# A change to a kernel

A Trainium2 kernel in raw Bass. Each change is traced through the code before it is run; then its result is given, and at the end why.

## The inputs

From the reference program:

~~~python
kernel_name = 'mk_seq_postln_d1_jaxref_r8_51399b'
_drawn_inputs = setup_inputs
def setup_inputs(seed: int=0):
    np.random.seed(seed)
    _w = jnp.asarray
    def _L0_attn_setup():
        import jax, jax.numpy as jnp
        import numpy as np
        import math
        B, S, D_IN, D_KQ, D_OUT = (4, 256, 128, 128, 128)
        key = jax.random.key(seed)
        ks = jax.random.split(key, 7)
        sc = 0.02
        return {'x': jax.random.normal(ks[0], (B, S, D_IN), jnp.float32), 'Wq': jax.random.normal(ks[1], (D_KQ, D_IN), jnp.float32) * sc, 'bq': jax.random.normal(ks[2], (D_KQ,), jnp.float32) * sc, 'Wk': jax.random.normal(ks[3], (D_KQ, D_IN), jnp.float32) * sc, 'bk': jax.random.normal(ks[4], (D_KQ,), jnp.float32) * sc, 'Wv': jax.random.normal(ks[5], (D_OUT, D_IN), jnp.float32) * sc, 'bv': jax.random.normal(ks[6], (D_OUT,), jnp.float32) * sc}
    _L0_attn_in = _L0_attn_setup()
    def _L0_ffn_setup():
        import jax, jax.numpy as jnp
        import numpy as np
        DIM = 128
        INTER = 128
        N_EXPERTS = 8
        TOPK = 2
        N_SHARED = 2
        key = jax.random.key(seed)
        ks = jax.random.split(key, 10)
        s = 0.02
        return {'x': jax.random.normal(ks[0], (4, 256, DIM), dtype=jnp.float32), 'gate_w': jax.random.normal(ks[1], (N_EXPERTS, DIM), dtype=jnp.float32) * s, 'gate_bias': jax.random.normal(ks[2], (N_EXPERTS,), dtype=jnp.float32) * s, 'w1': jax.random.normal(ks[3], (N_EXPERTS, INTER, DIM), dtype=jnp.float32) * s, 'w3': jax.random.normal(ks[4], (N_EXPERTS, INTER, DIM), dtype=jnp.float32) * s, 'w2': jax.random.normal(ks[5], (N_EXPERTS, DIM, INTER), dtype=jnp.float32) * s, 'sw1': jax.random.normal(ks[6], (N_SHARED * INTER, DIM), dtype=jnp.float32) * s, 'sw3': jax.random.normal(ks[7], (N_SHARED * INTER, DIM), dtype=jnp.float32) * s, 'sw2': jax.random.normal(ks[8], (DIM, N_SHARED * INTER), dtype=jnp.float32) * s}
    _L0_ffn_in = _L0_ffn_setup()
    _d = {'L0_attn_x': _L0_attn_in['x'], 'L0_attn_Wq': _L0_attn_in['Wq'], 'L0_attn_bq': _L0_attn_in['bq'], 'L0_attn_Wk': _L0_attn_in['Wk'], 'L0_attn_bk': _L0_attn_in['bk'], 'L0_attn_Wv': _L0_attn_in['Wv'], 'L0_attn_bv': _L0_attn_in['bv'], 'L0_ffn_gate_w': _L0_ffn_in['gate_w'], 'L0_ffn_gate_bias': _L0_ffn_in['gate_bias'], 'L0_ffn_w1': _L0_ffn_in['w1'], 'L0_ffn_w3': _L0_ffn_in['w3'], 'L0_ffn_w2': _L0_ffn_in['w2'], 'L0_ffn_sw1': _L0_ffn_in['sw1'], 'L0_ffn_sw3': _L0_ffn_in['sw3'], 'L0_ffn_sw2': _L0_ffn_in['sw2']}
    _x0 = _d['L0_attn_x']
    _d['L0_attn_x'] = jax.random.normal(jax.random.fold_in(jax.random.key(seed), 1), (2, 1024, 128), dtype=_x0.dtype)
    del _x0
    return _d
def setup_inputs(seed=0):
    import zlib
    import numpy as np
    out = dict(_drawn_inputs(seed))
    spreads = {}
    factors = {'L0_attn_Wq': 8.0,
     'L0_attn_bq': 8.0,
     'L0_attn_Wk': 8.0,
     'L0_attn_bk': 8.0,
     'L0_attn_Wv': 2.923,
     'L0_ffn_gate_w': 8.0,
     'L0_ffn_gate_bias': 8.0,
     'L0_ffn_w1': 8.0,
     'L0_ffn_w3': 8.0,
     'L0_ffn_w2': 8.0,
     'L0_ffn_sw1': 6.944,
     'L0_ffn_sw3': 6.895,
     'L0_ffn_sw2': 6.903}
    for name, (base, spread) in spreads.items():
        noise = np.random.default_rng([zlib.crc32(name.encode()), seed]).standard_normal(out[name].shape)
        drawn = base * np.exp(spread * noise) if base else spread * noise
        out[name] = jnp.asarray(drawn.astype(out[name].dtype))
    for name, factor in factors.items():
        out[name] = (out[name] * factor).astype(out[name].dtype)
    return out
~~~

## The kernel

This version passes the check below. Parts that the changes do not touch are left out, as marked.

~~~python
import concourse.bass as bass
from concourse import mybir
from contextlib import ExitStack
def attention_moe_block(nc, x, xT_in, w_att, cols_in, rows_in, w1T_in, w3T_in, w2T_in, out):
    f32, f32r, bf16 = mybir.dt.float32, mybir.dt.float32r, mybir.dt.bfloat16
    u32, i32 = mybir.dt.uint32, mybir.dt.int32
    ALU, ACT, AX = mybir.AluOpType, mybir.ActivationFunctionType, mybir.AxisListType
    B, S, D = x.shape
    P = 128
    C = 512
    CT = C // P
    ST = S // P
    NT = B * ST
    NCH = B * S // C
    E = cols_in.shape[1] - 2
    NE = w1T_in.shape[1] // P
    SH = NE - E
    TOPK = 2
    SCALE = float(D) ** -0.5
# ... lines 20 to 22 left out
    assert D == P and S == 2 * C and B == 2 and SH == 2
    MORE = (TOPK * S - 1) // P
    TILES = E + MORE
    FG = E // CT
    MG = -(-MORE // CT)
    RG = FG + MG
    RING = 7
    WRING = 6
    YRING = 3
    REGION = E * S + P
    ZEROS = 4
    GROUPS = [[(j0, min(j0 + CT, i + 1)) for j0 in range(0, i + 1, CT)] for i in range(ST)]
    G0 = [sum(len(g) for g in GROUPS[:i]) for i in range(ST + 1)]
# ... lines 36 to 42 stand in the diff
        return GPS * (g // ST) + G0[g % ST] + k
    M_USES = ["q01", "v01", "k10", "q10", "v10", "x1T0", "logits0", "k11", "q11", "rank0", "v11", "x1T1",
              "logits1", "rank1", "x1T2", "logits2", "rank2", "x1T3", "logits3", "rank3"]
    M = {name: n for n, name in enumerate(M_USES)}
    STEPS = ([("s", 0, s) for s in range(SH)] + [("r", n, 0) for n in range(B * RG)]
             + [("s", f, s) for f in (1, 2, 3) for s in range(SH)])
    STEP_OF = {(kind, n, s): j for j, (kind, n, s) in enumerate(STEPS)}
    Z_USES = [("s", 0)] + [("r", n) for n in range(B * RG)] + [("s", f) for f in (1, 2, 3)]
    Z = {use: n for n, use in enumerate(Z_USES)}
    def tiles_of(n):
        return CT if n % RG < FG else min(CT, MORE - CT * (n % RG - FG))
    def more_no(n):
        b, k = divmod(n, RG)
        return MG * b + k - FG if k >= FG else None
    def group_no(m):
        return RG * (m // MG) + FG + m % MG
    def x_loads(n):
        return sum(1 if more_no(k) is None else tiles_of(k) for k in range(n % RING, n + 1, RING))
    def w_loads(m):
        return sum(tiles_of(group_no(k)) for k in range(m % WRING, m + 1, WRING))
# ... lines 63 to 65 left out
    with ExitStack() as ctx:
        def sb(name, shape, dt=f32):
            return ctx.enter_context(nc.sbuf_tensor(name, shape, dt))
        def sem(name):
            return ctx.enter_context(nc.semaphore(name))
# ... lines 71 to 86 left out
        bv, gb = rows[:, 0:D], rows[:, D:D + E]
# ... lines 88 to 91 left out
        xs = sb("xs", [P, NT, D])
# ... lines 93 to 106 left out
        stats = sb("stats", [P, NT, 6])
        mv1 = sb("mv1", [P, NT, 2])
        mv2 = sb("mv2", [P, NT, 2])
        ve1 = sb("ve1", [P, NT])
        ve2 = sb("ve2", [P, NT])
        rstd1 = sb("rstd1", [P, NT])
        rstd2 = sb("rstd2", [P, NT])
        lmax = sb("lmax", [P, CT])
        cent = sb("cent", [P, NCH, CT, E])
        expo = sb("expo", [P, NCH, CT, E])
# ... lines 117 to 122 left out
        chosen = sb("chosen", [P, NCH, TOPK, CT, E])
        any16 = sb("any16", [P, NCH, CT, E], bf16)
        picked = sb("picked", [P, TOPK, CT, E])
        gates = sb("gates", [P, NCH, TOPK, CT])
# ... lines 127 to 133 stand in the diff
        past = sb("past", [P, MORE, E])
        past_n = sb("past_n", [P, MORE, E])
        tile_e = sb("tile_e", [P, MORE])
        tile_0 = sb("tile_0", [P, MORE])
        tile_in = sb("tile_in", [P, MORE])
        table = sb("table", [P, B, 2, MORE], i32)
        skip = sb("skip", [P, B, E])
        rank = sb("rank", [P, CT, E])
# ... lines 142 to 144 left out
        x_in = sb("x_in", [P, RING, CT, D])
        w_in = sb("w_in", [P, WRING, CT, 3 * P])
        xsT = sb("xsT", [P, 2, C])
        silu = sb("silu", [P, 2, C])
        h = sb("h", [P, 4, C])
        y_out = sb("y_out", [P, YRING, CT, D])
# ... lines 151 to 157 stand in the diff
        ps_t = ctx.enter_context(nc.psum_tensor("ps_t", [P, 2, C], f32))
        ps_z = ctx.enter_context(nc.psum_tensor("ps_z", [P, C], f32))
        ps_m = ctx.enter_context(nc.psum_tensor("ps_m", [P, C], f32))
        consts_ready, warm_ready = sem("consts_ready"), sem("warm_ready")
# ... lines 162 to 167 stand in the diff
        kq_made, kq_ready, v_made, v_ready = sem("kq_made"), sem("kq_ready"), sem("v_made"), sem("v_ready")
        m_made, m_free = sem("m_made"), sem("m_free")
        scores_ready, negmax_ready, probs_ready = sem("scores_ready"), sem("negmax_ready"), sem("probs_ready")
        pT_made, pT_by_act, pT_by_dve = sem("pT_made"), sem("pT_by_act"), sem("pT_by_dve")
        z_made, rinv_ready, y1_ready = sem("z_made"), sem("rinv_ready"), sem("y1_ready")
        stats1_ready, mv1_ready = sem("stats1_ready"), sem("mv1_ready")
        var1_ready, rstd1_ready, x1_ready = sem("var1_ready"), sem("rstd1_ready"), sem("x1_ready")
        x1T_ready, x1T_hi_ready, x1T_lo_ready = sem("x1T_ready"), sem("x1T_hi_ready"), sem("x1T_lo_ready")
        expo_ready, any_ready = sem("expo_ready"), sem("any_ready")
        slots_ready, table_ready, rows_y_ready = sem("slots_ready"), sem("table_ready"), sem("rows_y_ready")
        zeros_ready, xs_cleared = sem("zeros_ready"), [sem(f"xs_cleared{b}") for b in range(B)]
        scattered = [sem(f"scattered{b}") for b in range(B)]
        x_loaded = [sem(f"x_loaded{k}") for k in range(RING)]
        w_loaded = [sem(f"w_loaded{k}") for k in range(WRING)]
        xsT_made, xsT_ready = sem("xsT_made"), sem("xsT_ready")
        a_made, b_made, silu_ready, h_ready = sem("a_made"), sem("b_made"), sem("silu_ready"), sem("h_ready")
        ffn_made, z_free = sem("ffn_made"), sem("z_free")
        y_out_ready = sem("y_out_ready")
        y_stored = [sem(f"y_stored{k}") for k in range(YRING)]
        gathered = [[sem(f"gathered{f}{k}") for k in range(2)] for f in range(NCH)]
        y2_ready = sem("y2_ready")
        var2_ready, rstd2_ready, o_ready, stored = sem("var2_ready"), sem("rstd2_ready"), sem("o_ready"), sem("stored")
        block = ctx.enter_context(nc.Block())
        @block.sync
        def _(sp):
            sp.dma_start(xT[:, 0:C], xT_in[:, 0:C]).then_inc(ld_xT[0], 16)
            sp.dma_start(xT[:, C:S], xT_in[:, C:S]).then_inc(ld_xT[1], 16)
            sp.dma_start(xs[:, :, :], x.rearrange("b (t p) d -> p (b t) d", p=P)).then_inc(ld_x, 16)
# ... lines 196 to 216 left out
            def load_w(m):
                if m >= WRING:
                    sp.wait_ge(ffn_made, Z["r", group_no(m - WRING)] + 1)
                for t, e in enumerate(entries(group_no(m), 1, E - 1)):
                    sp.dma_start(w_in[:, m % WRING, t, :],
                                 w_all[bass.ds(e, 1)].rearrange("e p c -> p (e c)")).then_inc(w_loaded[m % WRING], 16)
            def load_x(n):
                if n >= RING:
                    sp.wait_ge(xsT_made, n - RING + 1)
                rows_in = xs_dram[n // RG]
                if more_no(n) is None:
                    e0 = CT * (n % RG)
# ... lines 229 to 234 left out
            def store(f, part=0, parts=1):
                sp.wait_ge(o_ready, f + part + 1)
                t0, t1 = CT * f + CT // parts * part, CT * f + CT // parts * (part + 1)
                sp.dma_start(out.rearrange("b (t p) d -> p (b t) d", p=P)[:, t0:t1, :], o[:, t0:t1, :]
                             ).then_inc(stored, 16)
# ... lines 240 to 250 stand in the diff
            store(NCH - 1, 1, 2)
            sp.wait_ge(stored, 16 * (NCH + 1))
        @block.gpsimd
        def _(pool):
            steps = [0]
            def link(ins):
                steps[0] += 1
                ins.then_inc(pool_step, 1)
                pool.wait_ge(pool_step, steps[0])
            link(nc.gpsimd.memset(ident[:, :], 0.0))
            nc.gpsimd.affine_select(out=ident[:, :], in_=ident[:, :], compare_op=ALU.not_equal, fill=1.0,
                                    base=0, pattern=[[-1, P]], channel_multiplier=1).then_inc(consts_ready, 1)
            link(nc.gpsimd.memset(ident16[:, :], 0.0))
            nc.gpsimd.affine_select(out=ident16[:, :], in_=ident16[:, :], compare_op=ALU.not_equal, fill=1.0,
                                    base=0, pattern=[[-1, P]], channel_multiplier=1).then_inc(consts_ready, 1)
            link(nc.gpsimd.memset(mask16[:, :], 0.0))
            nc.gpsimd.affine_select(out=mask16[:, :], in_=mask16[:, :], compare_op=ALU.is_ge, fill=MASKED,
                                    base=0, pattern=[[-1, P]], channel_multiplier=1).then_inc(consts_ready, 1)
            link(nc.gpsimd.memset(minus_half[:, :], -0.5))
# ... lines 270 to 275 left out
                nc.gpsimd.tensor_tensor(rstd1[:, g:g + 1], ve1[:, g:g + 1], minus_half[:, 0:1],
                                        ALU.pow).then_inc(rstd1_ready, 1)
            def rstd2_tiles(k, t0, t1):
# ... lines 279 to 284 stand in the diff
                    pool.wait_ge(xs_cleared[f // 2], 16)
                for k in range(TOPK):
                    nc.gpsimd.indirect_dma_start(
                        xs_dram[f // 2], bass.IndirectOffsetOnAxis(slots[:, f, k, t:t + 1], 0),
                        x1[:, CT * f + t, :], None).then_inc(scattered[f // 2], 16)
            def gather(f, t):
                if t == 0:
                    b = f // 2
                    pool.wait_ge(rows_y_ready, f + 1)
                    for k in range(YRING):
                        pool.wait_ge(y_stored[k], 16 * len(range(k, RG * (b + 1), YRING)))
# ... lines 296 to 301 left out
            link(nc.gpsimd.memset(before16[:, :], 0.0))
            link(nc.gpsimd.affine_select(out=before16[:, :], in_=before16[:, :], compare_op=ALU.is_ge, fill=1.0,
# ... lines 304 to 310 left out
            link(nc.gpsimd.memset(upto[:, :, :], 1.0))
            nc.gpsimd.affine_select(out=upto[:, :, :], in_=upto[:, :, :], compare_op=ALU.is_ge, fill=0.0,
                                    base=0, pattern=[[1, E], [-1, E]], channel_multiplier=0).then_inc(consts_ready, 1)
            for n in range(2):
# ... lines 315 to 326 stand in the diff
            for f in (0, 1, 2):
                for t in range(CT):
                    gather(f, t)
# ... lines 330 to 337 left out
            rstd2_tiles(4, 3 * CT + 2, NT)
        @block.scalar
        def _(act):
            act.dma_start(watt[:, :], w_att).then_inc(ld_watt, 16)
            act.dma_start(cols[:, :], cols_in).then_inc(ld_cols, 16)
            act.dma_start(rows[:, :], rows_in.partition_broadcast(P)).then_inc(ld_rows, 16)
# ... lines 344 to 350 left out
            def kq_later(b, n):
                m = M["kq"[n % 2] + f"{b}{n // 2}"]
                act.wait_ge(m_made, m + 1)
                kq_out(b, n, ps_m[:, :]).then_inc(m_free, 1)
            def exp(g):
                act.wait_ge(negmax_ready, g + 1)
                if g >= 2:
                    act.wait_ge(pT_made, group_of(g - 2, len(GROUPS[(g - 2) % ST])))
                w = (g % ST + 1) * P
                nc.scalar.activation(probs[:, g % 2, 0:w], ps_s[:, g % 2, 0:w], ACT.Exp,
                                     bias=negmax[:, g:g + 1], accum_out=rowsum[:, g:g + 1]).then_inc(probs_ready, 1)
            def pT_out(g):
                for k, (j0, j1) in enumerate(GROUPS[g % ST]):
                    n = group_of(g, k)
                    if not by_act(n):
# ... lines 366 to 371 stand in the diff
            def x1T_high(f):
                act.wait_ge(m_free, M[f"x1T{f}"] + 1)
                nc.scalar.copy(x1T_hi[:, f], x1T[:, f]).then_inc(x1T_hi_ready, 1)
            def router_exp(f):
                act.wait_ge(m_free, M[f"logits{f}"] + 1)
                nc.scalar.activation(expo[:, f], cent[:, f], ACT.Exp).then_inc(expo_ready, 1)
            def xsT_out(n):
                w = P * tiles_of(n)
                act.wait_ge(xsT_made, n + 1)
                if n >= 2:
                    act.wait_ge(b_made, STEP_OF["r", n - 2, 0] + 1)
                nc.scalar.copy(xsT[:, n % 2, 0:w], ps_t[:, n % 2, 0:w]).then_inc(xsT_ready, 1)
            def silu_step(j):
                w = C if STEPS[j][0] == "s" else P * tiles_of(STEPS[j][1])
# ... lines 386 to 388 left out
                nc.scalar.activation(silu[:, j % 2, 0:w], ps_s[:, j % 2, 0:w], ACT.Silu).then_inc(silu_ready, 1)
            def y_group_out(n):
                act.wait_ge(ffn_made, Z["r", n] + 1)
                if n >= YRING:
                    act.wait_ge(y_stored[n % YRING], 16 * (n // YRING))
                w = tiles_of(n)
                nc.scalar.copy(y_out[:, n % YRING, 0:w, :].rearrange("p t d -> p (t d)"),
                               ps_z[:, 0:P * w]).then_inc(z_free, 1)
            def y_store(n):
                b, k = divmod(n, RG)
                w = tiles_of(n)
                act.wait_ge(z_free, Z["r", n] + 1)
# ... lines 401 to 413 stand in the diff
                    kq_first(2, ps_z[:, :])
                if g == 1:
                    kq_later(0, 3)
                if g == 3:
# ... lines 418 to 458 stand in the diff
            def link(ins):
                steps[0] += 1
                ins.then_inc(dve_step, 1)
                dve.wait_ge(dve_step, steps[0])
            def row_max(g):
                dve.wait_ge(scores_ready, g + 1)
                nc.vector.tensor_reduce(negmax[:, g:g + 1], ps_s[:, g % 2, 0:(g % ST + 1) * P], AX.X, ALU.max,
                                        negate=True).then_inc(negmax_ready, 1)
            def pT_out(g):
                for k, (j0, j1) in enumerate(GROUPS[g % ST]):
# ... lines 469 to 474 left out
            def v_out(b, c, src):
                t0 = ST * b + CT * c
                return nc.vector.tensor_tensor(v[:, t0:t0 + CT, :], src.rearrange("p (t d) -> p t d", d=D),
                                               bv.unsqueeze(1).to_broadcast([P, CT, D]), ALU.add)
            def v_later(b, c):
                dve.wait_ge(m_made, M[f"v{b}{c}"] + 1)
                v_out(b, c, ps_m[:, :]).then_inc(m_free, 1)
            def norm1_rinv(g):
                dve.wait_ge(probs_ready, g + 1)
                nc.vector.reciprocal(rinv[:, g:g + 1], rowsum[:, g:g + 1]).then_inc(rinv_ready, 1)
            def norm1_sum(g):
# ... lines 486 to 491 stand in the diff
                                               xs[:, g, :], ALU.mult, ALU.add).then_inc(y1_ready, 1)
            def norm1_stats(g):
# ... lines 494 to 498 left out
            def norm1_var(g):
                dve.wait_ge(mv1_ready, g + 1)
                nc.vector.tensor_scalar(ve1[:, g:g + 1], mv1[:, g, 1:2], EPS, None, ALU.add).then_inc(var1_ready, 1)
# ... lines 502 to 509 left out
            def router_centre(f):
                dve.wait_ge(m_made, M[f"logits{f}"] + 1)
                lg = ps_m[:, 0:CT * E].rearrange("p (t e) -> p t e", e=E)
                link(nc.vector.tensor_reduce(lmax[:, :], lg, AX.X, ALU.max))
                nc.vector.tensor_tensor(cent[:, f], lg, lmax[:, :].unsqueeze(2).to_broadcast([P, CT, E]),
                                        ALU.subtract).then_inc(m_free, 1)
            def by_choice(ap):
                return ap.unsqueeze(1).to_broadcast([P, TOPK, CT, E])
            def router_top(f):
# ... lines 519 to 532 left out
                link(last)
                for k in range(TOPK):
                    last = nc.vector.tensor_tensor(chosen[:, f, k], expert_no[:, :, :],
                                                   topi[:, :, k:k + 1].to_broadcast([P, CT, E]), ALU.is_equal)
                link(last)
                nc.vector.tensor_tensor(any16[:, f], chosen[:, f, 0], chosen[:, f, 1], ALU.add).then_inc(any_ready, 1)
                link(nc.vector.tensor_tensor(picked[:, :, :, :], chosen[:, f], by_choice(score[:, :, :]), ALU.mult))
                link(nc.vector.tensor_reduce(gates[:, f], picked[:, :, :, :], AX.X, ALU.add))
            def router_slots(f):
                dve.wait_ge(m_made, M[f"rank{f}"] + 1)
                now = ps_m[:, 0:CT * E].rearrange("p (t e) -> p t e", e=E)
                ins = nc.vector.tensor_tensor(slot_no[:, f], now,
                                              region_no[:, :].unsqueeze(1).to_broadcast([P, CT, E]), ALU.add)
                if f % 2 == 0:
                    ins.then_inc(m_free, 1)
                    dve.wait_ge(m_free, M[f"rank{f}"] + 1)
                else:
                    link(ins)
# ... lines 551 to 562 stand in the diff
                link(nc.vector.tensor_tensor(past[:, :, :], tile_no[:, :].unsqueeze(2).to_broadcast([P, MORE, E]),
                                             tile_end[:, :].unsqueeze(1).to_broadcast([P, MORE, E]), ALU.is_ge))
                nc.vector.tensor_reduce(tile_e[:, :], past[:, :, :], AX.X, ALU.add)
                link(nc.vector.tensor_tensor(past_n[:, :, :], past[:, :, :],
                                             n_tiles[:, :].unsqueeze(1).to_broadcast([P, MORE, E]), ALU.mult))
                link(nc.vector.tensor_reduce(tile_0[:, :], past_n[:, :, :], AX.X, ALU.add))
                nc.vector.tensor_scalar(table[:, b, 1, :], tile_e[:, :], float(E - 1), None, ALU.min)
                link(nc.vector.tensor_tensor(tile_in[:, :], tile_no[:, :], tile_0[:, :], ALU.subtract))
                link(nc.vector.tensor_scalar(tile_in[:, :], tile_in[:, :], float(P), float(P), ALU.mult, ALU.add))
                link(nc.vector.scalar_tensor_tensor(tile_in[:, :], tile_e[:, :], float(S), tile_in[:, :],
                                                    ALU.mult, ALU.add))
                nc.vector.tensor_scalar(table[:, b, 0, :], tile_in[:, :], float(E * S), None,
                                        ALU.min).then_inc(table_ready, 1)
            def y_skip(b):
                link(nc.vector.tensor_tensor(skip[:, b, :], tile_end[:, :], n_tiles[:, :], ALU.subtract))
                link(nc.vector.scalar_tensor_tensor(skip[:, b, :], skip[:, b, :], float(P), skip_base[:, :],
                                                    ALU.mult, ALU.add))
            def y_rows(f):
                def by_tile(ap):
                    return ap.unsqueeze(1).to_broadcast([P, CT, E])
                nc.vector.tensor_tensor(row[:, :, :], slot_no[:, f], by_tile(row_base[:, :]), ALU.add)
                link(nc.vector.tensor_tensor(rank[:, :, :], slot_no[:, f], by_tile(region_no[:, :]), ALU.subtract))
                link(nc.vector.scalar_tensor_tensor(skipped[:, :, :], rank[:, :, :], float(P), by_tile(skip[:, f // 2, :]),
                                                    ALU.is_ge, ALU.mult))
                link(nc.vector.tensor_tensor(row[:, :, :], row[:, :, :], skipped[:, :, :], ALU.add))
                link(nc.vector.tensor_tensor(row_picked[:, :, :, :], chosen[:, f], by_choice(row[:, :, :]), ALU.mult))
                with nc.allow_low_precision("whole numbers below 2**24"):
                    nc.vector.tensor_reduce(rows_y[:, f], row_picked[:, :, :, :], AX.X, ALU.add).then_inc(rows_y_ready, 1)
            def h_step(j):
# ... lines 592 to 594 left out
                if j >= 4:
                    dve.wait_ge(ffn_made, Z[STEPS[j - 4][0:2]] + 1)
                nc.vector.tensor_tensor(h[:, j % 4, 0:w], silu[:, j % 2, 0:w], ps_s[:, j % 2, C:C + w],
                                        ALU.mult).then_inc(h_ready, 1)
            def shared_sum(f):
                dve.wait_ge(ffn_made, Z["s", f] + 1)
                nc.vector.tensor_tensor(y2[:, CT * f:CT * (f + 1), :], ps_z[:, :].rearrange("p (t d) -> p t d", d=D),
                                        x1[:, CT * f:CT * (f + 1), :], ALU.add).then_inc(z_free, 1)
# ... lines 603 to 612 left out
            def norm2_stats(f, t0=0, t1=CT):
# ... lines 614 to 619 left out
                link(last)
                nc.vector.tensor_scalar(ve2[:, g0:g1], mv2[:, g0:g1, 1], EPS, None, ALU.add).then_inc(var2_ready, 1)
# ... lines 622 to 630 left out
            nc.vector.memset(warm[:, :], 0.0).then_inc(warm_ready, 1)
# ... lines 632 to 635 left out
            nc.vector.tensor_scalar(bqk[:, 0:1], bqk[:, 0:1], SCALE, None, ALU.mult).then_inc(watt_ready, 1)
            row_max(0)
            dve.wait_ge(ld_rows, 16)
# ... lines 639 to 656 stand in the diff
                if g >= 1:
                    norm1_sum(g - 1)
# ... lines 659 to 680 stand in the diff
            norm1_sum(NT - 1)
            norm1_stats(NT - 1)
            norm1_mean(NT - 1)
            norm1_var(NT - 1)
            norm1_apply(NT - 2)
            router_slots(2)
            norm1_apply(NT - 1)
            for j in range(len(STEPS)):
                h_step(j)
# ... lines 690 to 703 stand in the diff
                    routed_sum(0)
                    norm2_stats(0)
                if STEPS[j] == ("s", 2, 0):
                    shared_sum(1)
                    routed_sum(1)
                    norm2_stats(1)
                if STEPS[j] == ("s", 3, 0):
                    shared_sum(2)
            shared_sum(3)
# ... lines 713 to 722 left out
            norm2_apply(4, 3 * CT + 2, NT)
        @block.tensor
        def _(pe):
# ... lines 726 to 736 left out
            def project_later(b, n):
                name = (["k", "q"][n % 2] + f"{b}{n // 2}") if n < 4 else f"v{b}{n - 4}"
                pe.wait_ge(ld_xT[2 if b else 1], 16)
                pe.wait_ge(m_free, M[name])
                project(b, n, ps_m[:, :]).then_inc(m_made, 1)
            def scores(g):
                b, i = divmod(g, ST)
                if i == 0:
                    if b:
                        pe.wait_ge(m_free, M["q10"] + 1)
                    else:
                        pe.wait_ge(kq_ready, 2)
                if i == CT:
                    pe.wait_ge(m_free, M[f"q{b}1"] + 1)
# ... lines 751 to 773 left out
            def attend(g):
# ... lines 775 to 778 left out
                if i == 0:
                    if b:
                        pe.wait_ge(m_free, M["v10"] + 1)
                    else:
                        pe.wait_ge(v_ready, 1)
                if i == CT:
                    pe.wait_ge(m_free, M[f"v{b}1"] + 1)
# ... lines 786 to 794 left out
            def transpose_x1(f):
                pe.wait_ge(x1_ready, CT * (f + 1))
                pe.wait_ge(m_free, M[f"x1T{f}"])
                for t in range(CT):
                    last = nc.tensor.transpose(ps_m[:, P * t:P * (t + 1)], x1[:, CT * f + t, :], ident[:, :])
                last.then_inc(m_made, 1)
            def logits(f):
                pe.wait_ge(m_free, M[f"logits{f}"])
                for t in range(CT):
                    last = mm(ps_m[:, E * t:E * (t + 1)], x1T[:, f, P * t:P * (t + 1)], gw, start=True, stop=True)
                last.then_inc(m_made, 1)
            def ranks(f):
                pe.wait_ge(any_ready, f + 1)
                pe.wait_ge(m_free, M[f"rank{f}"])
                now = any16[:, f].rearrange("p t e -> p (t e)")
                mm(ps_m[:, 0:CT * E], before16[:, :], now, start=True, stop=False)
                for k in range(1, CT):
                    last = mm(ps_m[:, E * k:E * CT], ones16[:, :], now[:, 0:E * (CT - k)], start=False,
                              stop=k == CT - 1 and f % 2 == 0)
                if f % 2:
                    for t in range(CT):
                        mm(ps_m[:, 0:CT * E], ones16[:, :],
                           any16[:, f - 1, t:t + 1, :].to_broadcast([P, CT, E]), start=False, stop=t == CT - 1)
                    for t in range(2 * CT):
                        last = mm(ps_m[:, CT * E:CT * E + E], ones16[:, :], any16[:, f - 1 + t // CT, t % CT, :],
                                  start=t == 0, stop=t == 2 * CT - 1)
                last.then_inc(m_made, 1)
            def transpose_x_in(n):
# ... lines 823 to 825 left out
                else:
                    pe.wait_ge(pT_by_act, groups_of(True, B * GPS))
                    pe.wait_ge(pT_by_dve, groups_of(False, B * GPS))
# ... lines 829 to 832 left out
            def weights_there(n):
                if more_no(n) is None:
                    pe.wait_ge(ld_we, 48)
                else:
# ... lines 837 to 843 stand in the diff
                else:
                    pe.wait_ge(probs_ready, NT)
                if kind == "s":
                    pe.wait_ge(x1T_lo_ready, n + 1)
                    pe.wait_ge(ws_lo_ready, 2)
                    for w, made in ((0, a_made), (1, b_made)):
                        to = ps_s[:, j % 2, C * w:C * (w + 1)]
                        w_hi, w_lo = ws_hi[w][:, P * s:P * (s + 1)], ws_lo[w][:, P * s:P * (s + 1)]
                        mm(to, w_lo, x1T_hi[:, n], start=True, stop=False)
                        mm(to, w_hi, x1T_lo[:, n], start=False, stop=False)
                        mm(to, w_hi, x1T_hi[:, n], start=False, stop=True).then_inc(made, 1)
                    return
                pe.wait_ge(xsT_ready, n + 1)
                weights_there(n)
                for w, made in ((0, a_made), (1, b_made)):
                    for t in range(tiles_of(n)):
                        last = mm(ps_s[:, j % 2, C * w + P * t:C * w + P * (t + 1)],
# ... lines 861 to 866 stand in the diff
                    return
                pe.wait_ge(h_ready, j + 1)
                use = Z[kind, n]
                if use:
                    pe.wait_ge(z_free, use)
                else:
                    pe.wait_ge(y1_ready, NT)
                if kind == "s":
                    pe.wait_ge(ld_ws[2], 16)
                    for t in range(CT):
                        for k in range(SH):
                            last = mm(ps_z[:, P * t:P * (t + 1)], h[:, (j - 1 + k) % 4, P * t:P * (t + 1)],
                                      ws[2][:, P * k:P * (k + 1)], start=k == 0, stop=k == SH - 1)
                else:
                    for t in range(tiles_of(n)):
                        last = mm(ps_z[:, P * t:P * (t + 1)], h[:, j % 4, P * t:P * (t + 1)],
                                  weights(n, t)[:, 2 * P:3 * P], start=True, stop=True)
                last.then_inc(ffn_made, 1)
# ... lines 885 to 894 left out
            for g in range(NT):
                if g + 1 < NT:
# ... lines 897 to 900 left out
                if g == 1:
                    project_later(0, 3)
                if g == 2:
                    project_later(0, 5)
                if g == 3:
                    project_later(1, 0)
                if g == 4:
                    project_later(1, 1)
# ... lines 909 to 957 stand in the diff
           L0_ffn_gate_bias, L0_ffn_w1, L0_ffn_w3, L0_ffn_w2, L0_ffn_sw1, L0_ffn_sw3, L0_ffn_sw2):
    import numpy as np
    import concourse.bacc as bacc
# ... lines 961 to 963 left out
    B, S, D = x.shape
    up = lambda shared, routed: np.concatenate(
        [np.asarray(shared), np.asarray(routed).reshape(-1, D)], axis=0).T
    down = np.concatenate(
        [np.asarray(L0_ffn_sw2).reshape(D, -1, D).transpose(2, 1, 0), np.asarray(L0_ffn_w2).transpose(2, 0, 1)],
        axis=1).reshape(D, -1)
    ins = {
        "x": x,
        "xT": x.reshape(B * S, D).T,
# ... lines 973 to 975 left out
        "w1T": up(L0_ffn_sw1, L0_ffn_w1),
# ... lines 977 to 989 left out
~~~

## The check

Each version is built for the chip and then run in the instruction-level simulator with its race detector on. The run must end, and the outputs must be finite and agree with the reference within bounds. A version can fail by a data race, a semaphore race, a deadlock, NaN or inf, wrong values, a read of memory that it has not written, or a refusal by the build. The simulator fills memory that was never written with NaN and refuses most reads of bytes that still belong to an earlier tile. The race detector takes semaphore waits and drains, with what follows from them, as order. Queue order serves between TensorE's matmuls and transposes, except in the row-tile case below; on another engine it does not order a compute instruction's write after an earlier compute instruction's read, whatever the distance. It also counts as data races, when nothing orders them, two engines on one PSUM bank and 32-partition quadrant, reads included; two matmuls from different row tiles of one tiling mode into one bank and quadrant; and two Pool instructions in which different Q7 cores both read or both write the same 16 partitions, the cores being counted from each operand's start partition. A wait on an engine's compute instruction covers its earlier compute instructions. Most reads of SBUF or PSUM bytes last written under another tensor's name are refused, padding included.

## Change 1, to the kernel above

~~~diff
--- before.py
+++ after.py
@@ -36,7 +36,7 @@
     GPS = G0[ST]
     BY_ACT = [0, 1, 1, 1, 0, 1, 1, 1, 0, 1, 0, 1]
     def by_act(n):
-        return BY_ACT[n % GPS] == 1
+        return n >= GPS or BY_ACT[n] == 1
     def groups_of(act, upto):
         return sum(by_act(n) == act for n in range(upto))
     def group_of(g, k):
@@ -127,7 +127,7 @@
         slot_no = sb("slot_no", [P, NCH, CT, E])
         slots = sb("slots", [P, NCH, TOPK, CT], i32)
         rows_y = sb("rows_y", [P, NCH, TOPK, CT], i32)
-        count = sb("count", [P, E], i32)
+        count = sb("count", [P, B, E], i32)
         n_tiles = sb("n_tiles", [P, E], i32)
         n_upto = sb("n_upto", [P, E, E])
         tile_end = sb("tile_end", [P, E])
@@ -151,7 +151,7 @@
         y_back = sb("y_back", [P, NCH, CT, TOPK, D])
         zeros = y_back[:, :, :, :, :].rearrange("p f t k d -> p (f t k d)")[:, 0:REGION // ZEROS]
         warm = sb("warm", [P, C], bf16)
-        dummy = sb("act_dummy", [P, 4])
+        act_dummy = sb("act_dummy", [P, 4])
         y2 = y1
         o = y2
         ps_s = ctx.enter_context(nc.psum_tensor("ps_s", [P, 2, S], f32))
@@ -162,6 +162,7 @@
         pool_step, dve_step = sem("pool_step"), sem("dve_step")
         ld_xT = [sem(f"ld_xT{k}") for k in range(3)]
         ld_watt, ld_cols, ld_rows, ld_x = sem("ld_watt"), sem("ld_cols"), sem("ld_rows"), sem("ld_x")
+        xs_ready = sem("xs_ready")
         ld_ws = [sem(f"ld_ws{n}") for n in "132"]
         w_all_made, ld_we = sem("w_all_made"), sem("ld_we")
         watt_ready, ws_hi_ready, ws_lo_ready = sem("watt_ready"), sem("ws_hi_ready"), sem("ws_lo_ready")
@@ -240,11 +241,14 @@
             sp.wait_ge(w_all_made, 48)
             for b in range(B):
                 sp.wait_ge(table_ready, b + 1)
-                for k in range(MG):
+                ahead = MG if b == 0 else WRING - MG + 1
+                for k in range(ahead):
                     load_w(MG * b + k)
                 sp.wait_ge(scattered[b], 16 * NT // B * TOPK)
                 for k in range(RG):
                     load_x(RG * b + k)
+                    if k >= FG and ahead + k - FG < MG:
+                        load_w(MG * b + ahead + k - FG)
             for f in range(NCH - 1):
                 store(f)
             store(NCH - 1, 0, 2)
@@ -279,6 +283,13 @@
                 pool.wait_ge(var2_ready, k + 1)
                 nc.gpsimd.tensor_tensor(rstd2[:, t0:t1], ve2[:, t0:t1], minus_half[:, 0:t1 - t0],
                                         ALU.pow).then_inc(rstd2_ready, 1)
+            def xs_with_bv(f):
+                if f == 2:
+                    pool.wait_ge(ld_rows, 16)
+                    pool.wait_ge(ld_x, 16)
+                t0, t1 = CT * f, CT * (f + 1)
+                nc.gpsimd.tensor_tensor(xs[:, t0:t1, :], xs[:, t0:t1, :],
+                                        bv.unsqueeze(1).to_broadcast([P, CT, D]), ALU.add).then_inc(xs_ready, 1)
             def scatter(f, t):
                 pool.wait_ge(slots_ready, f + 1)
                 if f % 2 == 0 and t == 0:
@@ -315,12 +326,15 @@
                 shared_low(n)
             for g in range(1, NT):
                 rstd1_tile(g)
+                if g in (3, 5):
+                    xs_with_bv(g // 2 + 1)
                 if ST <= g < ST + CT:
                     scatter(0, g - ST)
-                if ST + CT <= g < NT - 1:
-                    scatter(1, g - ST - CT)
+                if g == NT - 3:
+                    scatter(1, 0)
                 if g == NT - 2:
-                    scatter(1, CT - 1)
+                    for t in range(1, CT):
+                        scatter(1, t)
             for f in (2, 3):
                 for t in range(CT):
                     scatter(f, t)
@@ -366,6 +380,10 @@
                         continue
                     act.wait_ge(pT_made, n + 1)
                     nc.scalar.copy(pT[:, g % 2, P * j0:P * j1], ps_t[:, n % 2, 0:P * (j1 - j0)]).then_inc(pT_by_act, 1)
+            def v_later(b, c):
+                act.wait_ge(m_made, M[f"v{b}{c}"] + 1)
+                t0 = ST * b + CT * c
+                nc.scalar.copy(v[:, t0:t0 + CT, :].rearrange("p t d -> p (t d)"), ps_m[:, :]).then_inc(m_free, 1)
             def x1T_out(f):
                 act.wait_ge(m_made, M[f"x1T{f}"] + 1)
                 nc.scalar.copy(x1T[:, f], ps_m[:, :]).then_inc(m_free, 1)
@@ -401,13 +419,19 @@
                 act.dma_start(ys_dram[b][CT * P * k:CT * P * k + P * w, :].rearrange("(t p) d -> p t d", p=P),
                               y_out[:, n % YRING, 0:w, :]).then_inc(y_stored[n % YRING], 16)
             act.wait_ge(warm_ready, 1)
-            nc.scalar.activation(dummy[:, 0:1], warm[:, 0:1], ACT.Exp)
+            nc.scalar.activation(act_dummy[:, 0:1], warm[:, 0:1], ACT.Exp)
             act.wait_ge(ld_cols, 16)
             act.wait_ge(watt_ready, 2)
             kq_first(0, ps_s[:, 0, 0:C])
             kq_first(1, ps_s[:, 0, C:2 * C])
             exp(0)
             for g in range(NT):
+                if g == 7:
+                    kq_later(1, 2)
+                if g == 11:
+                    x1T_out(1)
+                if g == 14:
+                    x1T_out(2)
                 if g + 1 < NT:
                     exp(g + 1)
                 if g == 0:
@@ -418,41 +442,44 @@
                     kq_later(1, 0)
                 if g == 4:
                     kq_later(1, 1)
-                if g == 6:
-                    x1T_out(0)
+                if g == 5:
+                    v_later(1, 0)
                 if g == 7:
-                    router_exp(0)
-                    kq_later(1, 2)
-                if g == 8:
                     kq_later(1, 3)
-                if g == 10:
-                    x1T_out(1)
-                if g == 11:
-                    router_exp(1)
-                if g == 14:
-                    x1T_out(2)
+                if g == 9:
+                    v_later(1, 1)
                 if g == 15:
                     router_exp(2)
                 pT_out(g)
-                if g == 11:
+                if g == 5:
+                    x1T_out(0)
+                if g == 6:
+                    router_exp(0)
+                if g == 10:
                     x1T_high(0)
-            nc.scalar.activation(dummy[:, 1:2], warm[:, 0:1], ACT.Silu)
+                if g == 12:
+                    router_exp(1)
+            nc.scalar.activation(act_dummy[:, 1:2], warm[:, 0:1], ACT.Silu)
             for j in range(len(STEPS)):
                 kind, n, s = STEPS[j]
-                if kind == "r" and n + 1 < B * RG:
+                if kind == "r" and n + 1 < B * RG and n + 1 != RG:
                     xsT_out(n + 1)
                 silu_step(j)
                 if j == 1:
-                    nc.scalar.activation(dummy[:, 2:3], warm[:, 0:1], ACT.Exp)
+                    nc.scalar.activation(act_dummy[:, 2:3], warm[:, 0:1], ACT.Exp)
                     x1T_out(3)
+                    router_exp(3)
+                    nc.scalar.activation(act_dummy[:, 3:4], warm[:, 0:1], ACT.Silu)
                     xsT_out(0)
-                    router_exp(3)
-                    nc.scalar.activation(dummy[:, 3:4], warm[:, 0:1], ACT.Silu)
                 if 4 <= j < 3 + NCH:
                     x1T_high(j - 3)
-                if j and STEPS[j - 1][0] == "r":
+                if STEPS[j - 1][0] == "r" and STEPS[j - 1][1] != RG - 1:
                     y_group_out(STEPS[j - 1][1])
                     y_store(STEPS[j - 1][1])
+                if kind == "r" and n == RG - 1:
+                    y_group_out(n)
+                    y_store(n)
+                    xsT_out(RG)
         @block.vector
         def _(dve):
             steps = [0]
@@ -486,6 +513,8 @@
                 dve.wait_ge(z_made, g + 1)
                 if g == 0:
                     dve.wait_ge(ld_x, 16)
+                if g in (ST, ST + CT):
+                    dve.wait_ge(xs_ready, 1 + (g - ST) // CT)
                 dve.wait_ge(rinv_ready, g + 1)
                 t = g % CT
                 nc.vector.scalar_tensor_tensor(y1[:, g, :], ps_z[:, P * t:P * (t + 1)], rinv[:, g:g + 1],
@@ -551,12 +580,12 @@
                 link(nc.vector.tensor_tensor(picked[:, :, :, :], chosen[:, f], by_choice(slot_no[:, f]), ALU.mult))
                 with nc.allow_low_precision("whole numbers below 2**24"):
                     nc.vector.tensor_reduce(slots[:, f], picked[:, :, :, :], AX.X, ALU.add).then_inc(slots_ready, 1)
+            def router_counts(b):
+                nc.vector.tensor_scalar(count[:, b, :], ps_m[:, CT * E:CT * E + E], -1.0, 0.0,
+                                        ALU.add, ALU.max).then_inc(m_free, 1)
             def tile_table(b):
-                m = M[f"rank{2 * b + 1}"]
-                nc.vector.tensor_scalar(count[:, :], ps_m[:, CT * E:CT * E + E], -1.0, 0.0,
-                                        ALU.add, ALU.max).then_inc(m_free, 1)
-                dve.wait_ge(m_free, m + 1)
-                link(nc.vector.tensor_scalar(n_tiles[:, :], count[:, :], 7, None, ALU.arith_shift_right))
+                dve.wait_ge(m_free, M[f"rank{2 * b + 1}"] + 1)
+                link(nc.vector.tensor_scalar(n_tiles[:, :], count[:, b, :], 7, None, ALU.arith_shift_right))
                 link(nc.vector.tensor_tensor(n_upto[:, :, :], n_tiles[:, :].unsqueeze(1).to_broadcast([P, E, E]),
                                              upto[:, :, :], ALU.mult))
                 link(nc.vector.tensor_reduce(tile_end[:, :], n_upto[:, :, :], AX.X, ALU.add))
@@ -639,18 +668,19 @@
             dve.wait_ge(v_made, 1)
             v_out(0, 0, ps_t[:, 0, :]).then_inc(v_ready, 1)
             for g in range(NT):
-                if g == 7:
-                    router_centre(0)
                 if g == 9:
                     router_slots(0)
-                if g == 11:
+                if g == 12:
                     router_centre(1)
-                if g == 13:
+                if g == 14:
                     router_slots(1)
+                    router_counts(0)
                 if g == 15:
                     router_centre(2)
                 if g + 1 < NT:
                     row_max(g + 1)
+                if g == 6:
+                    router_centre(0)
                 norm1_rinv(g)
                 if g == 2:
                     v_later(0, 1)
@@ -659,22 +689,18 @@
                     norm1_stats(g - 1)
                     norm1_mean(g - 1)
                     norm1_var(g - 1)
-                if g == 9:
-                    v_later(1, 1)
                 if g >= 2:
                     norm1_apply(g - 2)
                 pT_out(g)
                 if g < 2:
                     shared_high(g)
-                if g == 5:
-                    v_later(1, 0)
                 if g == 7:
                     router_top(0)
-                if g == 11:
+                if g == 12:
                     router_top(1)
-                if g == 12:
+                if g == 13:
                     x1T_low(0)
-                if g == 13:
+                if g == 14:
                     tile_table(0)
                 if g == 15:
                     router_top(2)
@@ -690,14 +716,16 @@
                 if j == 1:
                     router_centre(3)
                     router_top(3)
+                    shared_sum(0)
                 if j == 2:
                     router_slots(3)
+                    router_counts(1)
                     y_skip(0)
+                if j == 3:
                     tile_table(1)
                     y_skip(1)
-                    shared_sum(0)
-                if 3 <= j < 3 + NCH:
-                    y_rows(j - 3)
+                if 4 <= j < 4 + NCH:
+                    y_rows(j - 4)
                 if 4 <= j < 3 + NCH:
                     x1T_low(j - 3)
                 if STEPS[j] == ("r", B * RG - 1, 0):
@@ -837,7 +865,7 @@
                     pe.wait_ge(w_loaded[more_no(n) % WRING], 16 * w_loads(more_no(n)))
             def weights(n, t):
                 return we[:, CT * (n % RG) + t, :] if more_no(n) is None else w_in[:, more_no(n) % WRING, t, :]
-            def up(j):
+            def up(j, between=None):
                 kind, n, s = STEPS[j]
                 if j >= 2:
                     pe.wait_ge(h_ready, j - 1)
@@ -861,6 +889,8 @@
                                   weights(n, t)[:, P * w:P * (w + 1)], xsT[:, n % 2, P * t:P * (t + 1)],
                                   start=True, stop=True)
                     last.then_inc(made, 1)
+                    if w == 0 and between:
+                        between()
             def down(j):
                 kind, n, s = STEPS[j]
                 if kind == "s" and s == 0:
@@ -909,49 +939,52 @@
                 if g == 5:
                     project_later(1, 4)
                 if g == 6:
-                    transpose_x1(0)
+                    logits(0)
                 if g == 7:
-                    project_later(1, 2)
-                if g == 8:
                     project_later(1, 3)
                 if g == 9:
                     project_later(1, 5)
-                if g == 10:
+                if g == 11:
                     transpose_x1(1)
                 if g == 14:
                     transpose_x1(2)
                 if g:
                     attend(g - 1)
                 transpose_probs(g)
+                if g == 5:
+                    transpose_x1(0)
                 if g == 6:
-                    logits(0)
+                    project_later(1, 2)
                 if g == 8:
                     ranks(0)
-                if g == 10:
+                if g == 11:
                     logits(1)
-                if g == 12:
+                if g == 13:
                     ranks(1)
                 if g == 14:
                     logits(2)
             attend(NT - 1)
-            ranks(2)
             for j in range(len(STEPS)):
                 kind, n, s = STEPS[j]
                 if j == 2:
+                    logits(3)
+                    down(1)
                     transpose_x_in(0)
                     transpose_x_in(1)
-                    logits(3)
-                    down(1)
                 if kind == "r" and 0 < n and n + 1 < B * RG and n + 1 != RG:
                     transpose_x_in(n + 1)
-                up(j)
+                if j == 2:
+                    up(j, lambda: ranks(3))
+                else:
+                    up(j)
+                if j == 0:
+                    ranks(2)
                 if j == 1:
                     transpose_x1(3)
-                if j == 2:
-                    ranks(3)
-                if j > 2:
+                if j > 2 and not (kind == "r" and n == RG):
                     down(j - 1)
                 if kind == "r" and n + 1 == RG:
+                    down(j)
                     transpose_x_in(RG)
             down(len(STEPS) - 1)
 def kernel(L0_attn_x, L0_attn_Wq, L0_attn_bq, L0_attn_Wk, L0_attn_bk, L0_attn_Wv, L0_attn_bv, L0_ffn_gate_w,
~~~

### Trace

1. Hunks in order.
 - `by_act`: groups n >= GPS (batch 1) all go to ACT.
 - `count` becomes [P, B, E].
 - `dummy` is renamed `act_dummy`.
 - New semaphore `xs_ready`.
 - SP: weight and x loads of batch 1 interleave.
 - Pool: `xs_with_bv` at g = 3, 5; scatters of f = 1 move.
 - ACT: new `v_later`; `kq_later`, `x1T_out`, `router_exp` and `x1T_high` move; tail reordered round r5.
 - DVE: `xs_ready` wait; `router_counts` split from `tile_table`; router calls, `shared_sum(0)`, `y_rows` move.
 - PE: `ps_m` uses move; `up` takes `between`; tail reordered.

2. Constants. S=1024, CT=4, ST=8, NT=16, NCH=4, E=8, GPS=4+8=12, MORE=15, FG=2, MG=4, RG=6. STEPS: j=0,1 shared 0; j=2..13 are r0..r11; j=14..19 shared. PSUM: `ps_s` 4 banks, `ps_t` 2, `ps_z` 1, `ps_m` 1.

3. Does PE still issue `ps_m` uses in `M_USES` order? g1 q01, g2 v01, g3 k10, g4 q10, g5 v10, g5 end x1T0, g6 logits0, g6 end k11, g7 q11, g8 rank0, g9 v11, g11 x1T1, g11 end logits1, g13 rank1, g14 x1T2, g14 end logits2, after up(0) rank2, after up(1) x1T3, then logits3, and rank3 inside up(2). This is numbers 0 to 19 exactly. Each use waits for `m_free` equal to its own number, so increments from ACT and DVE form one chain, and `ps_m` never has two engines at once.

4. Is each use freed once? ACT frees q01, k10, q10, v10 (`v_later`), x1T0, k11, q11, v11, x1T1, x1T2, x1T3. DVE frees v01, the logits, rank0 and rank2 in `router_slots`, and rank1 and rank3 in `router_counts`. DVE no longer calls `v_later(1, ...)`, so nothing is freed twice. Total 20.

5. Can the new places deadlock in g=5..7? x1T0 needs `x1_ready` 4, from `norm1_apply(3)` at DVE g5, which needs attend(4) at PE g5, issued earlier. ACT takes x1T0 after pT_out(5). logits0 (PE g6) waits `m_free` 6; DVE takes it after `row_max(7)`, whose scores precede it. k11 waits 7. ACT g7 takes k11 first, before exp(8), and PE issued it at the end of g6. q11 then waits 8 at PE g7 after scores(8). No cycle.

6. g=8..12? rank0 needs `any_ready` 1, DVE end of g7, which needs expo from ACT end of g6. `router_slots(0)` at DVE g9 takes it; v11 (PE g9) waits 10; ACT g9 takes it. x1T1 waits `x1_ready` 8 (apply(7), DVE g9) and 11. ACT takes it at the start of g11, needing only scores(12) ahead on PE, whose score buffer exp(10) released at ACT g9. `router_centre(1)` at DVE g12 reads logits1 issued at PE g11's end. These close.

7. g=12..15? `router_exp(1)` follows pT_out(12), `router_top(1)` ends DVE g12, rank1 comes at PE g13, and `router_slots(1)` plus `router_counts(0)` at DVE g14 bring `m_free` to 14. x1T2 waits for 14 and for `x1_ready` 12 (DVE g13); ACT at g14's start waits for it, with exp(14) already issued at g13. Moving ahead of exp(15) blocks none of these.

8. Is Pool's `scatter(1, 0)` at g == 13 a cycle? It waits `slots_ready` 2, from DVE g14's start. DVE needs up to then only Pool work queued ahead of it, such as rstd1 of lower tiles and `xs_ready`, and rstd1_tile(13) waits for var1 issued later in DVE g14 anyway. Scatters t=1..3 come at 14. The count 16*16/2*2=256 equals 2*4*2*16. Closed.

9. Does v without bias give right values? Batch 1 v10 and v11 are both copied bare, so every batch 1 row's attention lacks bv. The probabilities are normalised by `rinv`, so adding bv once to the residual is equivalent. `xs_with_bv`: 3//2+1=2 covers tiles 8..11, 5//2+1=3 covers 12..15. `norm1_sum(8)` waits `xs_ready` 1, `norm1_sum(12)` waits 2. Pool waits `ld_rows` and `ld_x` before its first read. The tensor_tensor is SBUF only and legal on Pool; DVE reads tiles 0..7 meanwhile, disjoint. Lines of `attend` and other possible xs readers are left out.

10. pT split: `groups_of` calls the same `by_act`, so the counters follow. DVE's pT_out issues nothing for g >= 8. The counts waited in `transpose_x_in` derive from the same function. ACT's write of `pT[:, g % 2]` follows transposes that PE issues after attend(g-2). The Trainium skill's PSUM page says matmuls complete in order, so `pT_made` covers that attend.

11. `count`, tile table: `tile_table(0)` waits `m_free` 14, which DVE's own `router_counts(0)` brings; `tile_table(1)` waits 20, the last. `n_tiles` and `tile_end` of batch 0 are read by `y_skip(0)` at j=2 with links, before `tile_table(1)` at j=3. `y_skip(1)` is linked before `y_rows(2)` at j=6. `picked` and `lmax` reuse has a link, or another DVE wait that covers the read, between every read and the next write.

12. Tail j=0..2. PE: up(0), rank2, up(1), x1T3, logits3, down(1), x_in(0), x_in(1), up(2) with rank3 between a and b. ACT j=1: x1T_out(3), router_exp(3), xsT_out(0). DVE j=1: h_step(1), router_centre(3), router_top(3), shared_sum(0). rank3 waits `any_ready` 4, set in DVE j=1; shared_sum(0) waits only down(1), issued earlier with h_ready 2. h_step(2) needs b of j=2, issued after rank3, and rank3 does not need h_step(2). So `between` makes no cycle. It writes `ps_m` while ACT reads `ps_s`: different banks.

13. Is z kept single? down(r0) waits `z_free` 1 from shared_sum(0). y2 aliases y1, whose tiles 0..3 were read long before with links in between.

14. Round r5 (j=7). ACT: silu(7), y_group_out(4), then y_group_out(5), y_store(5), xsT_out(6). PE: up(7), down(r4), down(r5), x_in(6). down(r5) waits `z_free` 6 from y_group_out(4) and h_ready 8, which needs silu(7), earlier on ACT. At r6 PE skips down(j-1) and ACT skips n=5: neither runs twice. At j=0, `STEPS[-1]` is a shared step, so no stray call.

15. SP batch 1: ahead=6-4+1=3: load_w 4, 5, 6; load_w(6) waits `ffn_made` 4 (r2). load_w(7) follows load_x(8) and waits 5 (r3), reached in step r4, while x(9) is first needed at r8. Ring counts are unchanged since slots differ.

16. `act_dummy` replaces all four printed uses of `dummy`, and column 3 fits width 4. Memory grows by 32 bytes a partition.

17. Forecast: no cycle, uncovered access or double count was found. The riskiest new access is Pool's in-place write of xs, closed by `dve.wait_ge(xs_ready, 1 + (g - ST) // CT)`. The remaining doubt sits in left-out lines.

Verdict before the run: it passes the check (chance of passing: 87 in 100).

### Result

The version passed the check. It also gave the right result on a Trainium2 chip.

## Why change 1 passed

A near version deadlocked:

~~~text
DeadlockException: Deadlock detected!
simulate(): machine quiescent with 15 timeline(s) still parked — deadlock:
  Core 0: PE waits for ACT, ACT waits for PE.
  Core 0: PE is stuck at I-2205 (Matmult, kernel.py:825): m_free (Sem125) is 13 and must be >= 14. ACT I-956 (TensorCopy, kernel.py:389) would add 1, but ACT is stuck at it; 6 more instructions would add to it.
  Core 0: ACT is stuck at I-956 (TensorCopy, kernel.py:389): m_made (Sem124) is 14 and must be >= 15. PE I-2208 (Matmult, kernel.py:825) would add 1, but comes 3 instructions after I-2205, where PE is stuck; 5 more instructions would add to it.
[cut]
~~~

From that version to this one:

~~~diff
--- before.py
+++ after.py
@@ -128,5 +128,5 @@
         slots = sb("slots", [P, NCH, TOPK, CT], i32)
         rows_y = sb("rows_y", [P, NCH, TOPK, CT], i32)
-        count = sb("count", [P, E], i32)
+        count = sb("count", [P, B, E], i32)
         n_tiles = sb("n_tiles", [P, E], i32)
         n_upto = sb("n_upto", [P, E, E])
@@ -581,10 +581,10 @@
                 with nc.allow_low_precision("whole numbers below 2**24"):
                     nc.vector.tensor_reduce(slots[:, f], picked[:, :, :, :], AX.X, ALU.add).then_inc(slots_ready, 1)
+            def router_counts(b):
+                nc.vector.tensor_scalar(count[:, b, :], ps_m[:, CT * E:CT * E + E], -1.0, 0.0,
+                                        ALU.add, ALU.max).then_inc(m_free, 1)
             def tile_table(b):
-                m = M[f"rank{2 * b + 1}"]
-                nc.vector.tensor_scalar(count[:, :], ps_m[:, CT * E:CT * E + E], -1.0, 0.0,
-                                        ALU.add, ALU.max).then_inc(m_free, 1)
-                dve.wait_ge(m_free, m + 1)
-                link(nc.vector.tensor_scalar(n_tiles[:, :], count[:, :], 7, None, ALU.arith_shift_right))
+                dve.wait_ge(m_free, M[f"rank{2 * b + 1}"] + 1)
+                link(nc.vector.tensor_scalar(n_tiles[:, :], count[:, b, :], 7, None, ALU.arith_shift_right))
                 link(nc.vector.tensor_tensor(n_upto[:, :, :], n_tiles[:, :].unsqueeze(1).to_broadcast([P, E, E]),
                                              upto[:, :, :], ALU.mult))
@@ -675,4 +675,5 @@
                 if g == 14:
                     router_slots(1)
+                    router_counts(0)
                 if g == 15:
                     router_centre(2)
@@ -719,4 +720,5 @@
                 if j == 2:
                     router_slots(3)
+                    router_counts(1)
                     y_skip(0)
                 if j == 3:
~~~

It holds because `ps_m` is one bank handed on through `m_free`, and rank1 is now given back early. `transpose_x1(2)` waits `m_free` for `M["x1T2"]`, which is 14, and on PE it stands before `attend(13)` in trip g=14. The fourteenth increment is rank1's. In `router_slots(1)` the odd branch only links, so the increment comes from `router_counts(0)`, which DVE issues at the top of g=14, before `norm1_sum(13)`.

In the near version that increment sat inside `tile_table(0)`, after `norm1_sum(13)`, whose `dve.wait_ge(z_made, g + 1)` needs `attend(13)`. PE waits for DVE and DVE for PE.

The message fits: PE I-2205 finds `m_free` 13 and needs 14, the first of four transposes; I-2208, three later, would raise `m_made`. ACT I-956 needs `m_made` 15, which is `x1T_out(2)`, so ACT is a victim. The printed part names PE and ACT; that DVE is parked at `norm1_sum(13)` is likely, since the rest is cut. The rule comes from the code: an engine's queue is in order, and a release must not stand behind a wait on work queued behind the waiter.

The trace in hindsight. The forecast was right. Steps 3, 4, 7 and 8 carried it: `M_USES` order, one release per use (11 on ACT, 9 on DVE, 20 in all), and `m_free` 14 reached at DVE g14's start. Step 7 tested ACT's place before `exp(15)` but left out the narrow point, that the release must come before `norm1_sum(13)`, because `attend(13)` is queued behind `transpose_x1(2)`. Step 17 instead named the in-place write of `xs` as riskiest; its wait does close it. Recounts of `ahead` 3, scatter total 256, `load_w(7)` waiting 5 and 32 bytes agree. Steps 5 to 7 and 9 lean on left-out lines for the place of `scores` and other readers of `xs`; the pass settles them.

To carry over. When uses of one shared PSUM bank are moved among engines, find for each release the waits ahead of it on its own queue, and check that none needs work queued behind the instruction that waits for that release.
